# A change to a kernel

A Trainium2 kernel in raw Bass. Each change is traced through the code before it is run; then its result is given, and at the end why.

## The inputs

From the reference program:

~~~python
kernel_name = 'mk_flamingo_gated_d1_seqx_r4_4fb9d1'
~~~

The reference program's inputs, by name, type and shape:

~~~text
x: float32 [4, 1024, 256]
ctx_1024: float32 [4, 154, 256]
mask_BxS2_bk0: bool [4, 154]
g_xattn: float32 [1]
g_ffn: float32 [1]
L0_xattn_W_Q: float32 [256, 256]
L0_xattn_b_Q: float32 [256]
L0_xattn_W_K: float32 [256, 256]
L0_xattn_b_K: float32 [256]
L0_xattn_W_V: float32 [256, 256]
L0_xattn_b_V: float32 [256]
L0_xattn_W_O: float32 [256, 256]
L0_xattn_b_O: float32 [256]
L0_ffn_w_gate: int32 [768, 256]
L0_ffn_w_up: int32 [768, 256]
L0_ffn_w_down: int32 [256, 768]
~~~

## The kernel

This version passes the check below. Parts that the changes do not touch are left out, as marked.

~~~python
from contextlib import ExitStack
import concourse.bass as bass
from concourse import mybir
ALU = mybir.AluOpType
ACT = mybir.ActivationFunctionType
AX = mybir.AxisListType
F32 = mybir.dt.float32
F16 = mybir.dt.float16
I32 = mybir.dt.int32
U8 = mybir.dt.uint8
P = 128
EPS = 1e-5
WEIGHT_SCALE = 1.0 / 127.0
BATCH, SEQ, DIM = 4, 1024, 256
KEYS = 154
HEADS = 16
DH = DIM // HEADS
HIDDEN = 768
CHUNK = 512
TILES = CHUNK // P
CHUNKS = BATCH * SEQ // CHUNK
PER_BATCH = SEQ // CHUNK
DT = DIM // P
HT = HIDDEN // P
PAIRS = HEADS // 2
GROUPS = PAIRS // 2
PAIR_KEYS = 2 * KEYS
ROWS = 103
TILE_ROWS = [ROWS, ROWS, PAIR_KEYS - 2 * ROWS]
SPLIT = KEYS - ROWS
ST_PER_GROUP = 2 * len(TILE_ROWS)
ST_PER_CHUNK = GROUPS * ST_PER_GROUP
# ... lines 33 to 44 stand in the diff
    out_rows = out.rearrange("b (n p) d -> p (b n) d", p=P)
    with ExitStack() as ctx:
        def sb(name, shape, dtype=F32, stack=ctx):
            return stack.enter_context(nc.sbuf_tensor(name, shape, dtype))
        def sem(name, stack=ctx):
            return stack.enter_context(nc.semaphore(name))
        x_sb = sb("x_sb", [P, CHUNKS * TILES, DIM])
        ident = sb("ident", [P, P])
        ffn_gate = sb("ffn_gate", [P, 1])
        wi_gu = sb("wi_gu", [P, DT, 2, HIDDEN], I32)
        wi_d = sb("wi_d", [P, HT, DIM], I32)
# ... lines 56 to 61 left out
        xh = sb("xh", [P, TILES, DIM])
        xh_t = sb("xh_t", [P, DT, CHUNK])
        weights_loaded = sem("weights_loaded")
        with ExitStack() as att_stack:
            attention(nc, att_stack, sb, sem, x_rows, x_sb, ident, ffn_gate, wi_gu, wi_d, stats,
# ... lines 67 to 72 left out
def first(n):
    return isinstance(n, int) and n == 0
# ... lines 75 to 83 left out
        last = dve.bn_stats(stats[:, t, :], x_sb[:, TILES * n + t, :])
# ... lines 85 to 88 left out
        last = dve.bn_aggr(mean_var[:, t, :], stats[:, t, :])
    last.then_inc(stats_done, 1)
def normalise_rows(dve, n, x_sb, xh, mean_var, rstd, pool_step, xt_psum, normed):
# ... lines 92 to 95 left out
        last = dve.tensor_scalar(xh[:, t, :], x_sb[:, TILES * n + t, :], mean_var[:, t, 0:1],
                                 rstd[:, t:t + 1], ALU.subtract, ALU.mult)
    last.then_inc(normed, 1)
def attention(nc, st, sb, sem, x_rows, x_sb, ident, ffn_gate, wi_gu, wi_d, stats, mean_var, var_eps,
              eps, minus_half, rstd, xh, xh_t, weights_loaded, ctx_t, mask, g_xattn, g_ffn,
              w_q, b_q, w_k, b_k, w_v, b_v, w_o, b_o, w_gate_t, w_up_t, w_down_t):
    def a_sb(name, shape, dtype=F32):
        return sb(name, shape, dtype, st)
    def a_sem(name):
        return sem(name, st)
    wq = a_sb("wq", [P, DT, DIM])
    wk = a_sb("wk", [P, DT, DIM])
    wv = a_sb("wv", [P, DT, DIM])
    wo = a_sb("wo", [P, DT, DIM])
    bq = a_sb("bq", [P, DT])
    bk = a_sb("bk", [P, DT])
    bv = a_sb("bv", [P, DIM])
    bo = a_sb("bo", [P, DIM])
    gates = a_sb("gates", [P, 2])
    att_gate = a_sb("att_gate", [P, 1])
    ctx2 = a_sb("ctx2", [P, DT, BATCH, 2, KEYS])
    mask_u8 = a_sb("mask_u8", [P, BATCH, KEYS], U8)
    mask_f = a_sb("mask_f", [P, BATCH, KEYS])
    some_valid = a_sb("some_valid", [P, BATCH])
# ... lines 120 to 125 stand in the diff
    k_stack = a_sb("k_stack", [P, BATCH, PAIRS, PAIR_KEYS], F16)
    v_all = a_sb("v_all", [P, BATCH, PAIRS, 4, 2, DH])
    v_cur = a_sb("v_cur", [P, PAIRS, 4, 2, DH])
    v_mid = a_sb("v_mid", [P, DIM])
    head_rows = a_sb("head_rows", [P, 2])
    q_hi = a_sb("q_hi", [P, DT, CHUNK], F16)
    q_lo = a_sb("q_lo", [P, DT, CHUNK], F16)
    q_stack = a_sb("q_stack", [P, 2, PAIRS, CHUNK], F16)
    waiter = a_sb("waiter", [P, 1])
    neg_max = a_sb("neg_max", [P, TILES, HEADS])
    neg_max_t = a_sb("neg_max_t", [HEADS, CHUNK], F16)
    probs = a_sb("probs", [P, 2 * ST_PER_GROUP, CHUNK])
    ou = a_sb("ou", [P, 2, CHUNK])
    rec = a_sb("rec", [P, 2, TILES, 4])
    att = a_sb("att", [P, TILES, DIM])
    att_t = a_sb("att_t", [P, DT, CHUNK])
# ... lines 142 to 155 stand in the diff
    k_step = a_sem("k_step")
    k_split = a_sem("k_split")
# ... lines 158 to 163 stand in the diff
    pool_step = a_sem("pool_step")
    normed = a_sem("normed")
    residual_ready = a_sem("residual_ready")
    xt_psum = a_sem("xt_psum")
    xt_sb = a_sem("xt_sb")
    q_psum = a_sem("q_psum")
    q_hi_done = a_sem("q_hi_done")
    q_lo_done = a_sem("q_lo_done")
    q_stacked = a_sem("q_stacked")
    mx_psum = a_sem("mx_psum")
    mx_reduced = a_sem("mx_reduced")
    mxt_psum = a_sem("mxt_psum")
    mxt_sb = a_sem("mxt_sb")
    max_stacked = a_sem("max_stacked")
    st_psum = a_sem("st_psum")
    exp_done = a_sem("exp_done")
    v_ready = [a_sem(f"v_ready{g}") for g in range(GROUPS)]
    pv_psum = a_sem("pv_psum")
    pv_sb = a_sem("pv_sb")
    nt_psum = a_sem("nt_psum")
    rec_done = a_sem("rec_done")
    att_done = a_sem("att_done")
    at_psum = a_sem("at_psum")
# ... lines 187 to 228 stand in the diff
                for block_row, part in ((0, q_hi), (32, q_hi), (64, q_lo)):
                    for j in range(4):
                        sp.dma_start(q_stack[block_row:block_row + 32, parity, j:PAIRS:4, :],
                                     part[32 * j:32 * j + 32, :, :]).then_inc(q_stacked, 16)
            def stack_max(n, parity):
                sp.wait_ge(mxt_sb, n + 1)
                for r in range(2):
                    sp.dma_start(q_stack[MAX_ROW + r:MAX_ROW + r + 1, parity, :, :],
                                 neg_max_t[r:HEADS:2, :]).then_inc(max_stacked, 16)
            def next_v(c, b, g):
# ... lines 239 to 304 stand in the diff
            prepare(1)
            with pool.Fori(0, CHUNKS - 2) as c:
                prepare(c + 2)
        @block.scalar
# ... lines 309 to 327 stand in the diff
                    act.wait_ge(pv_psum, GROUPS * c + (i // ST_PER_GROUP - 1 + CREDIT["pv_psum"]))
                n = TILE_ROWS[i % 3]
                act.activation(probs[0:n, i % (2 * ST_PER_GROUP), :], st_bank[i % 2][0:n, :], ACT.Exp,
                               scale=EXP_SCALE).then_inc(exp_done, 1)
# ... lines 332 to 374 stand in the diff
            dve.sem_inc(mx_reduced, CREDIT["mx_reduced"])
            dve.sem_inc(x1_done, CREDIT["x1_done"])
            def chunk_stats(n):
# ... lines 378 to 403 stand in the diff
                    for b in range(2):
                        last = dve.tensor_scalar(k_f[:, t, 2 * half + b, :],
                                                 st_bank[half][:, b * KEYS:b * KEYS + KEYS], bk[:, t:t + 1],
                                                 some_valid[:, 2 * half + b:2 * half + b + 1], ALU.add, ALU.mult)
                    last.then_inc(k_step, 1)
                dve.wait_ge(k_step, 3 * t + 2)
# ... lines 410 to 452 stand in the diff
                if not first(n):
# ... lines 454 to 461 stand in the diff
                dve.wait_ge(at_psum, DT * c + CREDIT["at_psum"])
                dst = att[:, :, 4 * DH * g:4 * DH * (g + 1)].rearrange("q t (h d) -> q t h d", h=4)
                dve.tensor_tensor(dst, src[:, :, :, 0, :], rec[:, g % 2].unsqueeze(3).broadcast_to([P, TILES, 4, DH]),
                                  ALU.mult).then_inc(att_done, 1)
            def residual(c, u):
# ... lines 467 to 498 stand in the diff
        @block.tensor
        def _(pe):
            pe.sem_inc(pv_psum, CREDIT["pv_psum"])
            pe.sem_inc(nt_psum, CREDIT["nt_psum"])
# ... lines 503 to 562 stand in the diff
                last.then_inc(nt_psum, 1)
            def att_transposes(c, t):
                pe.wait_ge(att_done, GROUPS * c + 2 * t + 2)
# ... lines 566 to 583 stand in the diff
                        pe.wait_ge(k_step, half + 1)
                    for k in range(DT):
# ... lines 586 to 679 stand in the diff
        return sb(name, shape, dtype, st)
    def f_sem(name):
        return sem(name, st)
    w_gu = f_sb("w_gu", [P, DT, 2, HIDDEN])
    w_d = f_sb("w_d", [P, HT, DIM])
    waiter = f_sb("f_waiter", [P, 1])
    silu = f_sb("silu", [P, 2, CHUNK])
    hidden = f_sb("hidden", [P, 2, HT, CHUNK])
    out_gate = f_sb("out_gate", [P, 1])
    def bank(name):
        return st.enter_context(nc.psum_tensor(name, [P, 512], F32))
# ... lines 691 to 700 left out
    xt_sb = f_sem("f_xt_sb")
# ... lines 702 to 718 left out
            def chunk(c, parity):
                sp.wait_ge(y_done, 2 * c + (2 + Y_CREDIT))
                rows = bass.ds(TILES * c, TILES)
                sp.dma_start(out_rows[:, rows, :], x_sb[:, rows, :]).then_inc(stored, 16)
# ... lines 723 to 726 left out
            def chunk(n, parity):
                inverse_deviation(pool, n, stats_done, pool_step, var_eps, mean_var, eps, minus_half, rstd)
# ... lines 729 to 732 left out
            def chunk(c, parity):
                for t in range(DT):
                    act.wait_ge(xt_psum, DT * c + t + 1)
                    if not first(c) and t == 0:
                        act.wait_ge(up_psum, HT * c)
                    act.copy(xh_t[:, t, :], xt_bank[t][:, :]).then_inc(xt_sb, 1)
                for h in range(HT):
                    act.wait_ge(gate_psum, HT * c + h + 1)
                    if not (first(c) and h < 2):
                        act.wait_ge(hidden_done, HT * c + h - 1)
                    act.activation(silu[:, h % 2, :], gate_bank[h % 2][:, :], ACT.Silu).then_inc(silu_done, 1)
# ... lines 744 to 748 left out
            def chunk_stats(n):
                row_stats(dve, n, x_sb, stats, mean_var, stats_step, stats_done, normed, waiter)
            def chunk_norm(n):
                normalise_rows(dve, n, x_sb, xh, mean_var, rstd, pool_step, xt_psum, normed)
# ... lines 753 to 779 left out
            def x_transposes(n):
                pe.wait_ge(normed, n + 1)
                for t in range(DT):
                    if not first(n):
                        pe.wait_ge(xt_sb, DT * n)
                    for i in range(TILES):
                        last = pe.transpose(xt_bank[t][:, P * i:P * i + P], xh[:, i, P * t:P * t + P], ident[:])
                    last.then_inc(xt_psum, 1)
# ... lines 788 to 818 left out
def kernel(**inputs):
# ... lines 820 to 841 left out
    for name, value in laid_out.items():
        value = _np.ascontiguousarray(value)
        arrays[f"in_{name}_dram"] = value
        args.append(nc.dram_tensor(f"in_{name}_dram", value.shape, _mybir.dt.from_np(value.dtype), kind="ExternalInput").ap())
# ... lines 846 to 849 left out
~~~

## The check

Each version is built for the chip and then run in the instruction-level simulator with its race detector on. The run must end, and the outputs must be finite and agree with the reference within bounds. A version can fail by a data race, a semaphore race, a deadlock, NaN or inf, wrong values, a read of memory that it has not written, or a refusal by the build. The simulator fills memory that was never written with NaN and refuses most reads of bytes that still belong to an earlier tile.

## Change 1, to the kernel above

~~~diff
--- before.py
+++ after.py
@@ -33,12 +33,12 @@
 PV_PARTS = [(0, 0), (1, 1), (1, 0), (2, 1)]
 QK_SCALE = 16.0
 MASK_ROW = 3 * 32
-MAX_ROW = MASK_ROW + 1
-STACK_ROWS = MAX_ROW + 2
+MAX_ROW = P - 2
 MASK_ONE = 32768.0
 MAX_UNIT = 4096.0
 EXP_SCALE = 1.0 / (QK_SCALE * QK_SCALE * DH ** 0.5)
 STACK_DMAS = 3 * 4
+K_STACK_DMAS = 3 * 2 + BATCH + 3
 def flamingo_block(nc, x, ctx_t, mask, g_xattn, g_ffn, w_q, b_q, w_k, b_k, w_v, b_v, w_o, b_o,
                    w_gate_t, w_up_t, w_down_t, out):
     x_rows = x.rearrange("b (n p) d -> p (b n) d", p=P)
@@ -120,6 +120,7 @@
     mask_row = a_sb("mask_row", [P, BATCH, KEYS], F16)
     mask_ones = a_sb("mask_ones", [P, CHUNK], F16)
     unit_row = a_sb("unit_row", [P, KEYS], F16)
+    k_scratch = nc.dram_tensor("k_scratch", (2, DIM, BATCH * KEYS), F16).ap()
     k_f = a_sb("k_f", [P, DT, BATCH, KEYS])
     k_hi = a_sb("k_hi", [P, DT, BATCH, KEYS], F16)
     k_lo = a_sb("k_lo", [P, DT, BATCH, KEYS], F16)
@@ -142,14 +143,24 @@
     def bank(name):
         return st.enter_context(nc.psum_tensor(name, [P, 512], F32))
     work = [bank(f"work{i}") for i in range(2)]
-    mx_bank = [bank(f"mx_bank{i}") for i in range(2)]
+    mx_bank = [bank(f"mx_bank{i}") for i in range(3)]
     st_bank = [bank(f"st_bank{i}") for i in range(2)]
-    pv_bank = [bank(f"pv_bank{i}") for i in range(2)]
-    att_params = a_sem("att_params")
+    pv_bank = bank("pv_bank")
+    k_params = a_sem("k_params")
+    q_params = a_sem("q_params")
+    v_params = a_sem("v_params")
+    o_params = a_sem("o_params")
+    mask_loaded = a_sem("mask_loaded")
+    gate_params = a_sem("gate_params")
+    bv_loaded = a_sem("bv_loaded")
     x_first = a_sem("x_first")
+    x_second = a_sem("x_second")
     x_rest = a_sem("x_rest")
     pool_init = a_sem("pool_init")
+    zeroed = a_sem("zeroed")
     params_ready = a_sem("params_ready")
+    wo_ready = a_sem("wo_ready")
+    bo_ready = a_sem("bo_ready")
     gates_tanh = a_sem("gates_tanh")
     mask_step = a_sem("mask_step")
     k_psum = a_sem("k_psum")
@@ -158,6 +169,7 @@
     v_psum = a_sem("v_psum")
     v_step = a_sem("v_step")
     v_done = a_sem("v_done")
+    k_bounced = a_sem("k_bounced")
     k_stacked = a_sem("k_stacked")
     stats_done = a_sem("stats_done")
     stats_step = a_sem("stats_step")
@@ -187,42 +199,34 @@
     at_sb = a_sem("at_sb")
     o_psum = a_sem("o_psum")
     x1_done = a_sem("x1_done")
+    v_banks = [st_bank[0], st_bank[1], pv_bank]
     MX = TILES * PAIRS
-    CREDIT = {"mx_reduced": 2, "exp_done": 2, "pv_psum": 2, "pv_sb": 2, "nt_psum": 2, "at_psum": DT,
+    MX_STEPS = [0, 11, 22, MX]
+    CREDIT = {"mx_reduced": 3, "exp_done": 2, "pv_psum": 2, "pv_sb": 2, "nt_psum": 2, "at_psum": DT,
               "o_psum": 2, "x1_done": 2}
     def all_chunks(engine, chunk):
         with engine.Fori(0, BATCH - 1) as b:
             for j in range(PER_BATCH):
-                chunk(b * PER_BATCH + j, b, j, True, True)
+                chunk(b * PER_BATCH + j, b, j)
         for j in range(PER_BATCH):
-            chunk((BATCH - 1) * PER_BATCH + j, BATCH - 1, j, j < PER_BATCH - 1, False)
+            chunk((BATCH - 1) * PER_BATCH + j, BATCH - 1, j)
+    def peeled(b):
+        return isinstance(b, int)
     with nc.Block() as block:
         @block.sync
         def _(sp):
+            rows = lambda w: w.rearrange("(t p) n -> p t n", p=P)
+            keys_t = rows(ctx_t).rearrange("p t (b k) -> p t b k", b=BATCH)
+            sp.dma_start(wk[:], rows(w_k)).then_inc(k_params, 16)
+            for t in range(DT):
+                sp.dma_start(ctx2[:, t, :, 0, :], keys_t[:, t]).then_inc(k_params, 16)
+            sp.dma_start(bk[:], b_k).then_inc(k_params, 16)
             sp.dma_start(x_sb[:, 0:TILES, :], x_rows[:, 0:TILES, :]).then_inc(x_first, 16)
-            rows = lambda w: w.rearrange("(t p) n -> p t n", p=P)
-            wide = lambda b: b.rearrange("(a n) -> a n", a=1)
-            loads = [(ctx2[:, :, :, i, :], rows(ctx_t).rearrange("p t (b k) -> p t b k", b=BATCH)) for i in range(2)]
-            loads += [
-                (wq[:], rows(w_q)), (wk[:], rows(w_k)), (wv[:], rows(w_v)), (wo[:], rows(w_o)),
-                (bq[:], b_q), (bk[:], b_k),
-                (bv[:], wide(b_v).broadcast_to([P, DIM])), (bo[:], wide(b_o).broadcast_to([P, DIM])),
-                (gates[:, 0:1], wide(g_xattn).broadcast_to([P, 1])), (gates[:, 1:2], wide(g_ffn).broadcast_to([P, 1])),
-                (mask_u8[:], mask.unsqueeze(0).broadcast_to([P, BATCH, KEYS])),
-            ]
-            split = []
-            for dst, src in loads:
-                if len(dst.shape) == 4:
-                    split += [(dst[:, t], src[:, t]) for t in range(DT)]
-                else:
-                    split.append((dst, src))
-            for dst, src in split:
-                sp.dma_start(dst, src).then_inc(att_params, 16)
-            assert len(split) == PARAM_DMAS
-            sp.dma_start(x_sb[:, TILES:, :], x_rows[:, TILES:, :]).then_inc(x_rest, 16)
-            sp.dma_start(wi_gu[:, :, 0, :], rows(w_gate_t)).then_inc(weights_loaded, 16)
-            sp.dma_start(wi_gu[:, :, 1, :], rows(w_up_t)).then_inc(weights_loaded, 16)
-            sp.dma_start(wi_d[:], rows(w_down_t)).then_inc(weights_loaded, 16)
+            sp.dma_start(wq[:], rows(w_q)).then_inc(q_params, 16)
+            sp.dma_start(bq[:], b_q).then_inc(q_params, 16)
+            for t in range(DT):
+                sp.dma_start(ctx2[:, t, :, 1, :], keys_t[:, t]).then_inc(v_params, 16)
+            sp.dma_start(wv[:], rows(w_v)).then_inc(v_params, 16)
             def stack_q(n, parity):
                 sp.wait_ge(q_hi_done, DT * n + DT)
                 sp.wait_ge(q_lo_done, DT * n + DT)
@@ -239,66 +243,82 @@
                 sp.wait_ge(pv_psum, GROUPS * c + (g + 1 + CREDIT["pv_psum"]))
                 sp.dma_start(v_cur[0:ROWS, 2 * g:2 * g + 2, :, :, :],
                              v_all[0:ROWS, b + 1, 2 * g:2 * g + 2, :, :, :]).then_inc(v_ready[g], 16)
-            sp.wait_ge(pool_init, 5)
             sp.wait_ge(k_split, DT)
-            for block_row, part in ((0, k_hi), (32, k_lo), (64, k_hi)):
-                for t in range(DT):
-                    for j in range(4):
-                        for r in range(2):
-                            sp.dma_start(
-                                k_stack[block_row + DH * r:block_row + DH * r + DH, :, 4 * t + j,
-                                        r * KEYS:r * KEYS + KEYS],
-                                part[32 * j + DH * r:32 * j + DH * r + DH, t, :, :]).then_inc(k_stacked, 16)
-            sp.wait_ge(pool_init, 10)
-            for parity in range(2):
-                sp.dma_start(q_stack[MASK_ROW:MASK_ROW + 1, parity, :, :],
-                             mask_ones[0:1, :].unsqueeze(1).broadcast_to([1, PAIRS, CHUNK])).then_inc(k_stacked, 16)
+            for i, part in enumerate((k_hi, k_lo)):
+                sp.dma_start(k_scratch[i].rearrange("(t p) n -> p t n", p=P),
+                             part[:].rearrange("p t b k -> p t (b k)")).then_inc(k_bounced, 16)
+            sp.wait_ge(pool_init, 4)
+            sp.wait_ge(k_bounced, 32)
+            for block_row, i in ((0, 0), (32, 1), (64, 0)):
+                for r in range(2):
+                    row = block_row + DH * r
+                    sp.dma_start(k_stack[row:row + DH, :, :, r * KEYS:r * KEYS + KEYS],
+                                 k_scratch[i].rearrange("(a r d) (b k) -> r d b a k", r=2, d=DH, k=KEYS)[r]
+                                 ).then_inc(k_stacked, 16)
             sp.wait_ge(mask_step, 4)
             for b in range(BATCH):
-                for r in range(2):
-                    sp.dma_start(k_stack[MASK_ROW:MASK_ROW + 1, b, :, r * KEYS:r * KEYS + KEYS],
-                                 mask_row[0:1, b, :].unsqueeze(1).broadcast_to([1, PAIRS, KEYS])).then_inc(k_stacked, 16)
-                    sp.dma_start(k_stack[MAX_ROW + r:MAX_ROW + r + 1, b, :, r * KEYS:r * KEYS + KEYS],
-                                 unit_row[0:1, :].unsqueeze(1).broadcast_to([1, PAIRS, KEYS])).then_inc(k_stacked, 16)
+                sp.dma_start(k_stack[MASK_ROW:MASK_ROW + 1, b, :, :].rearrange("q a (r k) -> q (a r) k", r=2),
+                             mask_row[0:1, b, :].unsqueeze(1).broadcast_to([1, HEADS, KEYS])).then_inc(k_stacked, 16)
+            for r in range(2):
+                sp.dma_start(k_stack[MAX_ROW + r:MAX_ROW + r + 1, :, :, r * KEYS:r * KEYS + KEYS]
+                             .rearrange("q b a k -> q (b a) k"),
+                             unit_row[0:1, :].unsqueeze(1).broadcast_to([1, BATCH * PAIRS, KEYS])).then_inc(k_stacked, 16)
+            sp.dma_start(q_stack[MASK_ROW:MASK_ROW + 1, :, :, :].rearrange("q s a n -> q (s a) n"),
+                         mask_ones[0:1, :].unsqueeze(1).broadcast_to([1, 2 * PAIRS, CHUNK])).then_inc(k_stacked, 16)
             stack_q(0, 0)
+            sp.dma_start(x_sb[:, TILES:2 * TILES, :], x_rows[:, TILES:2 * TILES, :]).then_inc(x_second, 16)
+            sp.dma_start(wo[:], rows(w_o)).then_inc(o_params, 16)
             sp.wait_ge(v_step, 2 + 4)
             sp.wait_ge(v_done, 2)
             for g in range(GROUPS):
                 sp.dma_start(v_cur[0:ROWS, 2 * g:2 * g + 2, :, :, :],
                              v_all[0:ROWS, 0, 2 * g:2 * g + 2, :, :, :]).then_inc(v_ready[g], 16)
+            stack_q(1, 1)
             stack_max(0, 0)
-            def chunk(c, b, j, prepares, more_batches):
-                if prepares:
-                    stack_q(c + 1, 1 - j)
-                if j == PER_BATCH - 1 and more_batches:
+            sp.dma_start(x_sb[:, 2 * TILES:, :], x_rows[:, 2 * TILES:, :]).then_inc(x_rest, 16)
+            sp.dma_start(wi_gu[:, :, 0, :], rows(w_gate_t)).then_inc(weights_loaded, 16)
+            sp.dma_start(wi_gu[:, :, 1, :], rows(w_up_t)).then_inc(weights_loaded, 16)
+            sp.dma_start(wi_d[:], rows(w_down_t)).then_inc(weights_loaded, 16)
+            def chunk(c, b, j):
+                moves_v = j == PER_BATCH - 1 and not peeled(b)
+                if moves_v:
                     for g in range(GROUPS - 1):
                         next_v(c, b, g)
-                if prepares:
+                if not (peeled(b) and j == PER_BATCH - 1):
                     stack_max(c + 1, 1 - j)
-                if j == PER_BATCH - 1 and more_batches:
+                if moves_v:
                     next_v(c, b, GROUPS - 1)
+                if not peeled(b):
+                    stack_q(c + 2, j)
             all_chunks(sp, chunk)
             sp.wait_ge(weights_loaded, 48)
         @block.gpsimd
         def _(pool):
+            wide = lambda v: v.rearrange("(a n) -> a n", a=1)
+            pool.dma_start(mask_u8[:], mask.unsqueeze(0).broadcast_to([P, BATCH, KEYS])).then_inc(mask_loaded, 16)
+            pool.dma_start(gates[:, 0:1], wide(g_xattn).broadcast_to([P, 1])).then_inc(gate_params, 16)
+            pool.dma_start(gates[:, 1:2], wide(g_ffn).broadcast_to([P, 1])).then_inc(gate_params, 16)
+            pool.dma_start(bv[:], wide(b_v).broadcast_to([P, DIM])).then_inc(bv_loaded, 16)
+            pool.dma_start(bo[:], wide(b_o).broadcast_to([P, DIM])).then_inc(gate_params, 16)
             pool.memset(ident[:], 0.0).then_inc(pool_init, 1)
-            pool.memset(k_stack[:].rearrange("p b a k -> p (b a k)").bitcast(mybir.dt.uint32), 0).then_inc(pool_init, 1)
-            pool.memset(head_rows[:], 1.0).then_inc(pool_init, 1)
             pool.memset(minus_half[:], -0.5).then_inc(pool_init, 1)
             pool.memset(eps[:], EPS).then_inc(pool_init, 1)
-            pool.wait_ge(pool_init, 5)
+            pool.memset(k_stack[:].rearrange("p b a k -> p (b a k)").bitcast(mybir.dt.uint32), 0).then_inc(pool_init, 1)
+            pool.wait_ge(pool_init, 4)
             pool.affine_select(out=ident[:], in_=ident[:], compare_op=ALU.not_equal, fill=1.0, base=0,
                                pattern=[[-1, P]], channel_multiplier=1).then_inc(pool_init, 1)
+            pool.memset(head_rows[:], 1.0).then_inc(pool_init, 1)
+            pool.memset(unit_row[:], MAX_UNIT).then_inc(pool_init, 1)
+            pool.memset(mask_ones[:], MASK_ONE).then_inc(pool_init, 1)
+            pool.wait_ge(pool_init, 6)
             pool.affine_select(out=head_rows[:, 0:1], in_=head_rows[:, 0:1], compare_op=ALU.is_gt, fill=0.0,
                                base=SPLIT, pattern=[[0, 1]], channel_multiplier=-1).then_inc(pool_init, 1)
             pool.affine_select(out=head_rows[:, 1:2], in_=head_rows[:, 1:2], compare_op=ALU.is_ge, fill=0.0,
                                base=-SPLIT, pattern=[[0, 1]], channel_multiplier=1).then_inc(pool_init, 1)
-            pool.memset(unit_row[:], MAX_UNIT).then_inc(pool_init, 1)
-            pool.memset(mask_ones[:], MASK_ONE).then_inc(pool_init, 1)
             def prepare(n):
                 inverse_deviation(pool, n, stats_done, pool_step, var_eps, mean_var, eps, minus_half, rstd)
                 pool.wait_ge(normed, n + 1)
-                pool.wait_ge(params_ready, 5)
+                pool.wait_ge(bo_ready, 1)
                 rows_n = x_sb[:, bass.ds(TILES * n, TILES), :]
                 pool.tensor_tensor(rows_n, rows_n, bo[:].unsqueeze(1).broadcast_to([P, TILES, DIM]), ALU.add).then_inc(residual_ready, 1)
             prepare(0)
@@ -309,19 +329,20 @@
         def _(act):
             act.sem_inc(exp_done, CREDIT["exp_done"])
             act.sem_inc(pv_sb, CREDIT["pv_sb"])
-            act.wait_ge(att_params, 16 * PARAM_DMAS)
-            act.activation(att_gate[:], gates[:, 0:1], ACT.Tanh).then_inc(gates_tanh, 1)
-            act.activation(ffn_gate[:], gates[:, 1:2], ACT.Tanh).then_inc(gates_tanh, 1)
+            act.wait_ge(q_params, 32)
+            act.mul(wq[:], wq[:], QK_SCALE).then_inc(params_ready, 1)
+            act.mul(bq[:], bq[:], QK_SCALE).then_inc(params_ready, 1)
+            act.wait_ge(params_ready, 2)
             def xt_copy(n, t):
                 act.wait_ge(xt_psum, DT * n + t + 1)
                 if not first(n):
                     act.wait_ge(q_psum, DT * n)
-                act.copy(xh_t[:, t, :], work[t][:, :]).then_inc(xt_sb, 1)
+                act.copy(xh_t[:, t, :], work[1 - t][:, :]).then_inc(xt_sb, 1)
             def q_copy(n, t):
                 act.wait_ge(q_psum, DT * n + t + 1)
                 if not first(n):
                     act.wait_ge(q_stacked, 16 * STACK_DMAS * n)
-                act.activation(q_hi[:, t, :], work[t][:, :], ACT.Identity, bias=bq[:, t:t + 1]).then_inc(q_hi_done, 1)
+                act.activation(q_hi[:, t, :], work[1 - t][:, :], ACT.Identity, bias=bq[:, t:t + 1]).then_inc(q_hi_done, 1)
             def exp_tile(c, i):
                 act.wait_ge(st_psum, ST_PER_CHUNK * c + i + 1)
                 if i % ST_PER_GROUP == 0:
@@ -332,43 +353,41 @@
             def pv_copy(c, g):
                 act.wait_ge(pv_psum, GROUPS * c + (g + 1 + CREDIT["pv_psum"]))
                 act.wait_ge(nt_psum, GROUPS * c + (g - 1 + CREDIT["nt_psum"]))
-                act.copy(ou[:, g % 2, :], pv_bank[g % 2][:, :]).then_inc(pv_sb, 1)
+                act.copy(ou[:, g % 2, :], pv_bank[:, :]).then_inc(pv_sb, 1)
             def at_copy(c, t):
                 act.wait_ge(at_psum, DT * c + (t + 1 + CREDIT["at_psum"]))
                 act.wait_ge(o_psum, 2 * c + CREDIT["o_psum"])
                 act.copy(att_t[:, t, :], work[0][:, :]).then_inc(at_sb, 1)
-            act.mul(wq[:], wq[:], QK_SCALE).then_inc(params_ready, 1)
-            act.mul(bq[:], bq[:], QK_SCALE).then_inc(params_ready, 1)
-            act.wait_ge(params_ready, 5)
-            for t in range(DT):
-                xt_copy(0, t)
-            for t in range(DT):
-                q_copy(0, t)
-            def chunk(c, b, j, prepares, more_batches):
-                n = c + 1
-                exp_tile(c, 0)
-                if prepares:
-                    xt_copy(n, 0)
-                exp_tile(c, 1)
-                if prepares:
-                    xt_copy(n, 1)
-                exp_tile(c, 2)
-                if prepares:
-                    q_copy(n, 0)
-                exp_tile(c, 3)
-                exp_tile(c, 4)
-                if prepares:
-                    q_copy(n, 1)
-                exp_tile(c, 5)
+            def prepare_q(n):
+                for t in range(DT):
+                    xt_copy(n, t)
+                for t in range(DT):
+                    q_copy(n, t)
+            prepare_q(0)
+            act.wait_ge(gate_params, 48)
+            act.wait_ge(o_params, 16)
+            act.activation(att_gate[:], gates[:, 0:1], ACT.Tanh).then_inc(gates_tanh, 1)
+            act.activation(ffn_gate[:], gates[:, 1:2], ACT.Tanh).then_inc(gates_tanh, 1)
+            act.wait_ge(gates_tanh, 2)
+            act.activation(wo[:], wo[:], ACT.Copy, scale=att_gate[:, 0:1]).then_inc(wo_ready, 1)
+            act.activation(bo[:], bo[:], ACT.Copy, scale=att_gate[:, 0:1]).then_inc(bo_ready, 1)
+            prepare_q(1)
+            for i in range(ST_PER_GROUP):
+                exp_tile(0, i)
+            def chunk(c, b, j):
                 for g in range(1, GROUPS):
                     for i in range(ST_PER_GROUP):
                         exp_tile(c, ST_PER_GROUP * g + i)
                         if i == 3:
                             pv_copy(c, g - 1)
-                    if g == 3:
-                        at_copy(c, 0)
+                at_copy(c, 0)
                 pv_copy(c, GROUPS - 1)
+                if not peeled(b):
+                    prepare_q(c + 2)
                 at_copy(c, 1)
+                if not (peeled(b) and j == PER_BATCH - 1):
+                    for i in range(ST_PER_GROUP):
+                        exp_tile(c + 1, i)
             all_chunks(act, chunk)
         @block.vector
         def _(dve):
@@ -378,26 +397,19 @@
                 row_stats(dve, n, x_sb, stats, mean_var, stats_step, stats_done, normed, waiter)
             def chunk_norm(n):
                 normalise_rows(dve, n, x_sb, xh, mean_var, rstd, pool_step, xt_psum, normed)
-            dve.wait_ge(x_first, 16)
-            chunk_stats(0)
-            chunk_norm(0)
-            dve.wait_ge(att_params, 16 * PARAM_DMAS)
-            dve.tensor_scalar(wk[:], wk[:], QK_SCALE, None, ALU.mult).then_inc(params_ready, 1)
-            dve.tensor_scalar(bk[:], bk[:], QK_SCALE, None, ALU.mult).then_inc(params_ready, 1)
-            dve.wait_ge(gates_tanh, 2)
-            dve.tensor_scalar(wo[:], wo[:], att_gate[:, 0:1], None, ALU.mult).then_inc(v_step, 1)
-            dve.tensor_scalar(bo[:], bo[:], att_gate[:, 0:1], None, ALU.mult).then_inc(params_ready, 1)
-            dve.wait_ge(params_ready, 5)
+            dve.memset(q_stack[96:P, :, :, :].rearrange("p s a n -> p (s a n)").bitcast(mybir.dt.uint32), 0).then_inc(zeroed, 1)
+            dve.wait_ge(mask_loaded, 16)
             dve.tensor_copy(mask_f[:], mask_u8[:]).then_inc(mask_step, 1)
             dve.wait_ge(mask_step, 1)
             dve.tensor_reduce(some_valid[:], mask_f[:], AX.X, ALU.min).then_inc(mask_step, 1)
             dve.wait_ge(mask_step, 2)
-            dve.tensor_scalar(some_valid[:], some_valid[:], -1.0, 1.0, ALU.mult, ALU.add).then_inc(mask_step, 1)
+            dve.tensor_scalar(some_valid[:], some_valid[:], -QK_SCALE, QK_SCALE, ALU.mult, ALU.add).then_inc(mask_step, 1)
             dve.wait_ge(mask_step, 3)
             for b in range(BATCH):
-                last = dve.tensor_scalar(mask_row[:, b, :], mask_f[:, b, :], some_valid[:, b:b + 1], -MASK_ONE,
-                                         ALU.mult, ALU.mult)
+                last = dve.tensor_scalar(mask_row[:, b, :], mask_f[:, b, :], some_valid[:, b:b + 1],
+                                         -MASK_ONE / QK_SCALE, ALU.mult, ALU.mult)
             last.then_inc(mask_step, 1)
+            dve.wait_ge(k_params, 64)
             for t in range(DT):
                 for half in range(2):
                     dve.wait_ge(k_psum, 2 * t + half + 1)
@@ -410,43 +422,46 @@
                 dve.tensor_copy(k_hi[:, t], k_f[:, t]).then_inc(k_step, 1)
                 dve.wait_ge(k_step, 3 * t + 3)
                 dve.tensor_tensor(k_lo[:, t], k_f[:, t], k_hi[:, t], ALU.subtract).then_inc(k_split, 1)
+            dve.wait_ge(x_first, 16)
+            chunk_stats(0)
+            chunk_norm(0)
             def q_low(n, t):
                 dve.wait_ge(q_hi_done, DT * n + t + 1)
                 if not first(n):
                     dve.wait_ge(q_stacked, 16 * STACK_DMAS * n)
-                dve.scalar_tensor_tensor(q_lo[:, t, :], work[t][:, :], bq[:, t:t + 1], q_hi[:, t, :],
+                dve.scalar_tensor_tensor(q_lo[:, t, :], work[1 - t][:, :], bq[:, t:t + 1], q_hi[:, t, :],
                                          ALU.add, ALU.subtract).then_inc(q_lo_done, 1)
-            for t in range(DT):
-                q_low(0, t)
-            dve.wait_ge(x_rest, 16)
-            chunk_stats(1)
-            chunk_norm(1)
             dve.memset(v_all[:, :, :, :, 1, :], 1.0)
             dve.memset(v_all[96:P, :, :, 3, 0, :], 0.0).then_inc(v_step, 1)
-            dve.wait_ge(v_step, 2)
+            dve.memset(v_cur[96:P, :, :, :, :], 0.0).then_inc(zeroed, 1)
+            for t in range(DT):
+                q_low(0, t)
+            dve.memset(probs[96:P, :, :].rearrange("p s n -> p (s n)"), 0.0).then_inc(zeroed, 1)
+            dve.wait_ge(x_second, 16)
+            chunk_stats(1)
+            dve.wait_ge(v_step, 1)
             dve.wait_ge(pool_init, 10)
+            dve.wait_ge(bv_loaded, 16)
             bv_heads = bv[:].rearrange("p (a r d) -> p a r d", r=2, d=DH)
-            for b in range(BATCH):
+            def v_of_batch(b):
                 for part, (tile, r) in enumerate(PV_PARTS):
                     m = TILE_ROWS[tile]
-                    if part != 2:
-                        dve.wait_ge(v_psum, 3 * b + tile + 1)
-                    src = st_bank[tile % 2] if tile < 2 else pv_bank[0]
+                    dve.wait_ge(v_psum, 3 * b + tile + 1)
+                    src = v_banks[tile]
                     heads = src[0:m, 0:DIM].rearrange("p (a r d) -> p a r d", r=2, d=DH)[:, :, r, :]
                     dve.tensor_tensor(v_all[0:m, b, :, part, 0, :], heads, bv_heads[0:m, :, r, :],
                                       ALU.add).then_inc(v_step, 1)
                     if tile == 1:
-                        dve.wait_ge(v_step, 4 * b + part + 3)
+                        dve.wait_ge(v_step, 4 * b + part + 2)
                         both = v_all[0:m, b, :, part, :, :]
                         dve.tensor_scalar(both, both, head_rows[0:m, r:r + 1], None, ALU.mult).then_inc(v_done, 1)
-            def max_tile(n, t, p):
-                m = PAIRS * t + p
-                if m == 0:
-                    if not first(n):
-                        dve.wait_ge(mxt_psum, n)
+            def max_tile(n, m):
+                t, p = divmod(m, PAIRS)
+                if m == 0 and not first(n):
+                    dve.wait_ge(mxt_psum, n)
                 dve.wait_ge(mx_psum, MX * n + m + 1)
                 dve.tensor_reduce(neg_max[:, t, 2 * p:2 * p + 2],
-                                  mx_bank[m % 2][:, 0:PAIR_KEYS].rearrange("q (r k) -> q r k", r=2),
+                                  mx_bank[m % 3][:, 0:PAIR_KEYS].rearrange("q (r k) -> q r k", r=2),
                                   AX.X, ALU.max, negate=True).then_inc(mx_reduced, 1)
             def max_copy(n):
                 dve.wait_ge(mxt_psum, n + 1)
@@ -454,8 +469,8 @@
                     dve.wait_ge(max_stacked, 16 * 2 * n)
                 dve.tensor_scalar(neg_max_t[:, :], work[0][0:HEADS, :], 1.0 / MAX_UNIT, None,
                                   ALU.mult).then_inc(mxt_sb, 1)
-            def normalise(c, g, bank_of):
-                src = bank_of[:, :].rearrange("q (t h e d) -> q t h e d", t=TILES, h=4, e=2)
+            def normalise(c, g):
+                src = work[g % 2 if g < 2 else 1][:, :].rearrange("q (t h e d) -> q t h e d", t=TILES, h=4, e=2)
                 dve.wait_ge(nt_psum, GROUPS * c + (g + 1 + CREDIT["nt_psum"]))
                 dve.reciprocal(rec[:, g % 2], src[:, :, :, 1, 0]).then_inc(rec_done, 1)
                 dve.wait_ge(rec_done, GROUPS * c + g + 1)
@@ -467,32 +482,37 @@
                 dve.wait_ge(o_psum, 2 * c + (u + 1 + CREDIT["o_psum"]))
                 dve.wait_ge(residual_ready, c + 1)
                 rows = x_sb[:, bass.ds(TILES * c + 2 * u, 2), :]
-                dve.tensor_tensor(rows, rows, work[1 - u][:, :].rearrange("q (t d) -> q t d", t=2),
+                dve.tensor_tensor(rows, rows, work[u][:, :].rearrange("q (t d) -> q t d", t=2),
                                   ALU.add).then_inc(x1_done, 1)
-            for t in range(TILES):
-                for p in range(PAIRS):
-                    max_tile(0, t, p)
+            v_of_batch(0)
+            chunk_norm(1)
+            for b in range(1, BATCH):
+                v_of_batch(b)
+            for t in range(DT):
+                q_low(1, t)
+            for m in range(MX):
+                max_tile(0, m)
             max_copy(0)
-            def chunk(c, b, j, prepares, more_batches):
-                n = c + 1
-                if prepares:
+            dve.wait_ge(x_rest, 16)
+            def chunk(c, b, j):
+                last_chunk = peeled(b) and j == PER_BATCH - 1
+                if not peeled(b):
+                    chunk_stats(c + 2)
+                for g in range(1, GROUPS):
+                    if not last_chunk:
+                        for m in range(MX_STEPS[g - 1], MX_STEPS[g]):
+                            max_tile(c + 1, m)
+                    if g == 1 and not peeled(b):
+                        chunk_norm(c + 2)
+                    if g >= 2:
+                        normalise(c, g - 2)
+                normalise(c, 2)
+                if not last_chunk:
+                    max_copy(c + 1)
+                if not peeled(b):
                     for t in range(DT):
-                        q_low(n, t)
-                if more_batches:
-                    chunk_stats(c + 2)
-                    chunk_norm(c + 2)
-                for g in range(1, GROUPS):
-                    if prepares:
-                        for p in range(PAIRS):
-                            max_tile(n, g - 1, p)
-                    if g >= 2:
-                        normalise(c, g - 2, work[(g - 2) % 2])
-                normalise(c, 2, work[1])
-                if prepares:
-                    for p in range(PAIRS):
-                        max_tile(n, TILES - 1, p)
-                    max_copy(n)
-                normalise(c, 3, work[1])
+                        q_low(c + 2, t)
+                normalise(c, 3)
                 for u in range(2):
                     residual(c, u)
             all_chunks(dve, chunk)
@@ -503,60 +523,57 @@
             pe.sem_inc(at_psum, CREDIT["at_psum"])
             pe.sem_inc(o_psum, CREDIT["o_psum"])
             def x_transposes(n, t):
+                bank_of = work[1 - t]
                 if t == 0:
                     pe.wait_ge(normed, n + 1)
-                if isinstance(n, int) and n == 0:
-                    pass
-                else:
-                    pe.wait_ge(x1_done, 2 * n + ((2 if t == 0 else 1) - 4 + CREDIT["x1_done"]))
                 for i in range(TILES):
-                    last = pe.transpose(work[t][:, P * i:P * i + P], xh[:, i, P * t:P * t + P], ident[:])
+                    last = pe.transpose(bank_of[:, P * i:P * i + P], xh[:, i, P * t:P * t + P], ident[:])
                 last.then_inc(xt_psum, 1)
             def q_project(n, t):
                 pe.wait_ge(xt_sb, DT * n + DT)
                 for k in range(DT):
-                    last = pe.matmul(work[t][:, :], wq[:, k, P * t:P * t + P], xh_t[:, k, :],
+                    last = pe.matmul(work[1 - t][:, :], wq[:, k, P * t:P * t + P], xh_t[:, k, :],
                                      start=(k == 0), stop=(k == DT - 1))
                 last.then_inc(q_psum, 1)
-            def max_scores(n, b, parity, t, p):
-                m = PAIRS * t + p
+            def max_scores(n, b, parity, m):
+                t, p = divmod(m, PAIRS)
                 if m == 0:
                     pe.wait_ge(q_stacked, 16 * STACK_DMAS * (n + 1))
-                pe.wait_ge(mx_reduced, MX * n + (m - 1 + CREDIT["mx_reduced"]))
-                pe.matmul(mx_bank[m % 2][:, 0:PAIR_KEYS], q_stack[0:MAX_ROW, parity, p, P * t:P * t + P],
+                before = m - 3 if m >= 3 else (MX - 2, MX - 1, MX - 3)[m] - MX
+                pe.wait_ge(mx_reduced, MX * n + (before + 1 + CREDIT["mx_reduced"]))
+                pe.matmul(mx_bank[m % 3][:, 0:PAIR_KEYS], q_stack[0:MAX_ROW, parity, p, P * t:P * t + P],
                           k_stack[0:MAX_ROW, b, p, :], start=True, stop=True).then_inc(mx_psum, 1)
             def max_transposes(n):
-                pe.wait_ge(mx_reduced, MX * n + MX + CREDIT["mx_reduced"])
+                pe.wait_ge(mx_reduced, MX * n + (MX + CREDIT["mx_reduced"]))
                 for i in range(TILES):
                     last = pe.transpose(work[0][0:HEADS, P * i:P * i + P], neg_max[:, i, :], ident[:])
                 last.then_inc(mxt_psum, 1)
             def scores(c, b, parity, i):
                 if i == 0:
                     pe.wait_ge(max_stacked, 16 * 2 * (c + 1))
-                g, tile = i // ST_PER_GROUP, i % 3
-                p = i // 3
+                tile, p = i % 3, i // 3
                 m = TILE_ROWS[tile]
                 pe.wait_ge(exp_done, ST_PER_CHUNK * c + (i - 1 + CREDIT["exp_done"]))
-                pe.matmul(st_bank[i % 2][0:m, :], k_stack[0:STACK_ROWS, b, p, ROWS * tile:ROWS * tile + m],
-                          q_stack[0:STACK_ROWS, parity, p, :], start=True, stop=True).then_inc(st_psum, 1)
+                pe.matmul(st_bank[i % 2][0:m, :], k_stack[:, b, p, ROWS * tile:ROWS * tile + m],
+                          q_stack[:, parity, p, :], start=True, stop=True).then_inc(st_psum, 1)
             def values(c, b, g, second):
                 if not second:
                     pe.wait_ge(exp_done, ST_PER_CHUNK * c + (ST_PER_GROUP * (g + 1) + CREDIT["exp_done"]))
                     pe.wait_ge(v_ready[g], 16 * b + 16)
-                    pe.wait_ge(pv_sb, GROUPS * c + (g - 1 + CREDIT["pv_sb"]))
+                    pe.wait_ge(pv_sb, GROUPS * c + (g + CREDIT["pv_sb"]))
                 for p in range(2):
                     for part in (2 * second, 2 * second + 1):
                         tile, r = PV_PARTS[part]
-                        m = TILE_ROWS[tile]
                         at = 32 * (2 * p + r)
                         last = pe.matmul(
-                            pv_bank[g % 2][at:at + 32, :],
-                            v_cur[0:m, 2 * g + p, part, :, :].rearrange("k e d -> k (e d)"),
-                            probs[0:m, (ST_PER_GROUP * g + 3 * p + tile) % (2 * ST_PER_GROUP), :],
+                            pv_bank[at:at + 32, :],
+                            v_cur[:, 2 * g + p, part, :, :].rearrange("k e d -> k (e d)"),
+                            probs[:, (ST_PER_GROUP * g + 3 * p + tile) % (2 * ST_PER_GROUP), :],
                             start=not second, stop=bool(second))
                 if second:
                     last.then_inc(pv_psum, 1)
-            def norm_transposes(c, g, bank_of):
+            def norm_transposes(c, g):
+                bank_of = work[g % 2 if g < 2 else 1]
                 pe.wait_ge(pv_sb, GROUPS * c + (g + 1 + CREDIT["pv_sb"]))
                 for i in range(TILES):
                     last = pe.transpose(bank_of[:, P * i:P * i + P], ou[:, g % 2, P * i:P * i + P], ident[:])
@@ -566,18 +583,26 @@
                 for i in range(TILES):
                     last = pe.transpose(work[0][:, P * i:P * i + P], att[:, i, P * t:P * t + P], ident[:])
                 last.then_inc(at_psum, 1)
-            def out_project(c, u):
-                if u == 0:
+            def out_project(c, u, i):
+                if u == 0 and i == 0:
                     pe.wait_ge(at_sb, DT * c + DT)
-                for i in range(2):
+                for k in range(DT):
+                    q0 = P * (2 * u + i)
+                    last = pe.matmul(work[u][:, DIM * i:DIM * i + DIM], att_t[:, k, q0:q0 + P],
+                                     wo[:, k, :], start=(k == 0), stop=(k == DT - 1))
+                if i == 1:
+                    last.then_inc(o_psum, 1)
+            def v_project(b):
+                for tile in range(3):
+                    m = TILE_ROWS[tile]
+                    if b:
+                        pe.wait_ge(v_step, 1 + 4 * (b - 1) + (1, 3, 4)[tile])
+                    keys = ctx2[:, :, b, :, :].rearrange("p t r k -> p t (r k)")
                     for k in range(DT):
-                        q0 = P * (2 * u + i)
-                        last = pe.matmul(work[1 - u][:, DIM * i:DIM * i + DIM], att_t[:, k, q0:q0 + P],
-                                         wo[:, k, :], start=(k == 0), stop=(k == DT - 1))
-                last.then_inc(o_psum, 1)
-            pe.wait_ge(att_params, 16 * PARAM_DMAS)
-            pe.wait_ge(params_ready, 5)
-            pe.wait_ge(pool_init, 10)
+                        last = pe.matmul(v_banks[tile][0:m, 0:DIM], keys[:, k, ROWS * tile:ROWS * tile + m], wv[:, k, :],
+                                         start=(k == 0), stop=(k == DT - 1))
+                    last.then_inc(v_psum, 1)
+            pe.wait_ge(k_params, 64)
             for t in range(DT):
                 for half in range(2):
                     if t:
@@ -586,94 +611,85 @@
                         last = pe.matmul(st_bank[half][:, 0:PAIR_KEYS], wk[:, k, P * t:P * t + P],
                                          ctx2[:, k, 2 * half:2 * half + 2, 0, :], start=(k == 0), stop=(k == DT - 1))
                     last.then_inc(k_psum, 1)
+            pe.wait_ge(pool_init, 5)
             for t in range(DT):
                 x_transposes(0, t)
+            pe.wait_ge(params_ready, 2)
             for t in range(DT):
                 q_project(0, t)
-            pe.wait_ge(k_split, DT)
-            for b in range(BATCH):
-                for tile in range(3):
-                    m = TILE_ROWS[tile]
-                    dst = st_bank[tile % 2] if tile < 2 else pv_bank[0]
-                    if b:
-                        pe.wait_ge(v_step, 2 + 4 * (b - 1) + (1, 3, 4)[tile])
-                    keys = ctx2[:, :, b, :, :].rearrange("p t r k -> p t (r k)")
-                    for k in range(DT):
-                        last = pe.matmul(dst[0:m, 0:DIM], keys[:, k, ROWS * tile:ROWS * tile + m], wv[:, k, :],
-                                         start=(k == 0), stop=(k == DT - 1))
-                    last.then_inc(v_psum, 1)
+            pe.wait_ge(v_params, 48)
+            v_project(0)
+            pe.wait_ge(q_lo_done, DT)
+            for t in range(DT):
+                x_transposes(1, t)
+            for b in range(1, BATCH):
+                v_project(b)
+            for t in range(DT):
+                q_project(1, t)
             pe.wait_ge(k_stacked, 16 * K_STACK_DMAS)
-            for t in range(TILES):
-                for p in range(PAIRS):
-                    max_scores(0, 0, 0, t, p)
-            pe.wait_ge(q_lo_done, 1)
+            pe.wait_ge(zeroed, 3)
+            pe.wait_ge(v_step, 1 + 4 * BATCH)
+            for m in range(MX):
+                max_scores(0, 0, 0, m)
+            pe.wait_ge(q_lo_done, 2 * DT)
             max_transposes(0)
+            for i in range(ST_PER_GROUP):
+                scores(0, 0, 0, i)
             pe.wait_ge(mxt_sb, 1)
-            pe.wait_ge(q_lo_done, DT)
-            pe.wait_ge(v_step, 2 + 4 * BATCH)
-            def chunk(c, b, j, prepares, more_batches):
+            pe.wait_ge(wo_ready, 1)
+            def chunk(c, b, j):
                 n, nb, nj = c + 1, (b if j == 0 else b + 1), 1 - j
-                def maxes(t, first, last):
-                    if prepares:
-                        for p in range(first, last):
-                            max_scores(n, nb, nj, t, p)
-                scores(c, b, j, 0)
-                if prepares:
-                    x_transposes(n, 0)
-                scores(c, b, j, 1)
-                if prepares:
-                    x_transposes(n, 1)
-                scores(c, b, j, 2)
-                if prepares:
-                    q_project(n, 0)
-                scores(c, b, j, 3)
-                scores(c, b, j, 4)
-                if prepares:
-                    q_project(n, 1)
-                scores(c, b, j, 5)
+                last_chunk = peeled(b) and j == PER_BATCH - 1
                 for g in range(1, GROUPS):
                     i = ST_PER_GROUP * g
+                    m0, m1 = MX_STEPS[g - 1], MX_STEPS[g]
+                    order = list(range(m0, m1))
+                    def maxes(count):
+                        for _ in range(count):
+                            if order and not last_chunk:
+                                max_scores(n, nb, nj, order.pop(0))
                     for s in range(2):
                         scores(c, b, j, i + 2 * s)
-                        maxes(g - 1, 2 * s, 2 * s + 1)
+                        maxes(2)
                         scores(c, b, j, i + 2 * s + 1)
-                        maxes(g - 1, 2 * s + 1, 2 * s + 2)
+                        maxes(1)
                         values(c, b, g - 1, s)
                     scores(c, b, j, i + 4)
-                    maxes(g - 1, 4, 5)
+                    maxes(2)
                     scores(c, b, j, i + 5)
-                    maxes(g - 1, 5, PAIRS)
-                    if g == 2:
-                        if prepares:
-                            pe.wait_ge(q_lo_done, DT * n + 1)
-                        else:
-                            pe.wait_ge(x1_done, 2 * c + CREDIT["x1_done"])
-                        norm_transposes(c, 0, work[0])
-                    if g == 3:
-                        if prepares:
-                            pe.wait_ge(q_lo_done, DT * n + 2)
-                        norm_transposes(c, 1, work[1])
-                        att_transposes(c, 0)
-                pe.wait_ge(att_done, GROUPS * c + 2)
-                norm_transposes(c, 2, work[1])
-                maxes(TILES - 1, 0, PAIRS)
+                    maxes(MX)
+                    if g >= 2:
+                        pe.wait_ge(x1_done, 2 * c + (g - 3 + CREDIT["x1_done"]))
+                        norm_transposes(c, g - 2)
+                att_transposes(c, 0)
+                norm_transposes(c, 2)
                 values(c, b, GROUPS - 1, 0)
-                values(c, b, GROUPS - 1, 1)
-                if prepares:
+                if not last_chunk:
                     pe.wait_ge(at_sb, DT * c + 1)
                     max_transposes(n)
+                values(c, b, GROUPS - 1, 1)
                 pe.wait_ge(att_done, GROUPS * c + 3)
-                norm_transposes(c, 3, work[1])
-                if prepares:
+                if not peeled(b):
+                    x_transposes(c + 2, 0)
+                    pe.wait_ge(mxt_sb, n + 1)
+                    x_transposes(c + 2, 1)
+                    q_project(c + 2, 0)
+                    q_project(c + 2, 1)
+                    pe.wait_ge(q_lo_done, DT * (c + 2) + 1)
+                norm_transposes(c, 3)
+                if not peeled(b):
+                    pe.wait_ge(q_lo_done, DT * (c + 2) + 2)
+                elif not last_chunk:
                     pe.wait_ge(mxt_sb, n + 1)
                 else:
                     pe.wait_ge(at_sb, DT * c + 1)
                 att_transposes(c, 1)
-                out_project(c, 0)
-                out_project(c, 1)
+                for i in range(ST_PER_GROUP):
+                    if not last_chunk:
+                        scores(n, nb, nj, i)
+                    if 1 <= i <= 4:
+                        out_project(c, (i - 1) // 2, (i - 1) % 2)
             all_chunks(pe, chunk)
-PARAM_DMAS = 15
-K_STACK_DMAS = 3 * DT * 4 * 2 + 2 + 4 * BATCH
 def feed_forward(nc, st, sb, sem, out_rows, x_sb, ident, ffn_gate, wi_gu, wi_d, stats, mean_var,
                  var_eps, eps, minus_half, rstd, xh, xh_t, weights_loaded):
     def f_sb(name, shape, dtype=F32):
~~~

### Trace

1. Hunks in order.
   - Constants: `MAX_ROW = P - 2` = 126, `STACK_ROWS` goes, `K_STACK_DMAS` = 13.
   - DRAM `k_scratch` is new.
   - PSUM: three `mx_bank`, one `pv_bank`.
   - Semaphores: `att_params` is split into seven, plus `x_second`, `zeroed`, `wo_ready`, `bo_ready`, `k_bounced`.
   - SP: load order changes, k goes through `k_scratch`, mask, unit and ones rows are copied with fewer DMAs, and chunk c stacks q for c+2.
   - Pool: broadcast loads, reordered memsets, `prepare` waits on `bo_ready`.
   - ACT: q scaling, tanh, `wo`/`bo` scaling, `prepare_q`, score tiles of group 0 moved to the end of a chunk.
   - DVE: zero memsets, mask and k first, max tiles on three banks, work banks swapped.
   - PE: matching reorder, full 128-row contractions, `v_project`, split `out_project`.

2. PSUM space: 2 work + 3 mx + 2 st + 1 pv = 8 banks of [P, 512] fp32, 2 KiB each. That fills the 8 banks exactly. `a_sb` gains no tensor in the printed lines, and `k_scratch` is DRAM.

3. `k_stacked` count: 3 × 2 copies from scratch, 4 mask rows, 2 unit rows, 1 ones row, so 13. PE waits for 16 × 13, which agrees. `k_params`: wk, two ctx2, bk = 64, as waited. `v_params`: two ctx2, wv = 48. `gate_params`: two gates and bo = 48. `q_params`: 32. All are waited for in full.

4. Scratch bounce: can the read of `k_scratch` precede its write? Two DMAs each add 16 to `k_bounced`, and SP waits for 32 before the first scratch read. The Trainium skill (DMA: Bandwidth & Descriptors) says order between DMAs comes only from the completion semaphore, and that wait is present. The scratch row index is 32a + 16r + d, so `(a r d)` matches head pairs. The destination is [16, 4, 8, 154] and the source `d b a k` has the same shape.

5. `pool_init` order after the change, by value reached: ident 1, minus_half 2, eps 3, k_stack 4, ident select 5, head_rows 6, `pool.memset(unit_row[:], MAX_UNIT)` 7, `pool.memset(mask_ones[:], MASK_ONE)` 8, selects 9 and 10. Who reads the last two rows, and behind which wait? SP reads them in
   `unit_row[0:1, :].unsqueeze(1).broadcast_to([1, BATCH * PAIRS, KEYS])`
   and in
   `mask_ones[0:1, :].unsqueeze(1).broadcast_to([1, 2 * PAIRS, CHUNK])`.
   SP's printed waits before them are `k_split` 2, `pool_init` 4, `k_bounced` 32 and `mask_step` 4. The removed lines held `sp.wait_ge(pool_init, 10)` before the ones-row copy. Value 4 covers the `k_stack` memset only. Directly, nothing covers values 7 and 8.

6. Is there an indirect edge?
   - `mask_step` 4 comes from DVE, whose earlier waits are `mask_loaded` 16 and its own steps. The mask DMA was issued by Pool before any memset, so its completion says nothing of the memsets.
   - `k_split` comes from DVE after `k_params` 64 and `k_psum`. Those matmuls on PE follow `pe.wait_ge(k_params, 64)`, while `pe.wait_ge(pool_init, 5)` stands after them and reaches only 5 anyway.
   - `k_bounced` comes from SP's own DMAs, which read DVE output.
   - DVE's `pool_init` 10 wait stands later, in front of `v_of_batch`, and SP's unit and ones copies do not wait on anything after it.

   No chain leads from increments 7 or 8 to these two DMAs. The writes of `unit_row` and `mask_ones` and their reads by SP are unordered.

7. How would it look in time? The k_stack memset covers 4·8·308·2 = 19712 bytes per partition, 4928 words. The small memsets follow soon after, while SP spends two rounds of DMA completion on the bounce. The data may well be written in time, so an early read is not assured. The missing edge stays, and the race detector is on. An order by usual duration is not an order.

8. Zeroing of `q_stack[96:P]`: does the ones-row DMA at partition 96 race it? The DVE memset stands before the mask work on the same strict FIFO queue, and SP waits for `mask_step` 4. PE also waits for `zeroed` 3 before `max_scores`. This target is ordered; its source in step 5 is not.

9. Full contraction, `k_stack[:, b, p, ...]` with 128 rows: rows 97 to 125 are zero in both operands, and rows 126 and 127 are unit rows against the max rows. `probs[96:P]` and `v_cur[96:P]` are zeroed, with `zeroed` 3 waited for by PE before the first score, so exp comes later. Tile 2 writes 102 rows and its slots keep i % 3, so row 102 stays zero. `v_cur` rows 96 to 102 are rewritten by DMA after `v_step` 6, which DVE reaches after that memset.

10. The removed `pe.wait_ge(k_split, DT)`: may `v_project(0)` overwrite `st_bank` while DVE reads k? PE first passes `normed` 1 in `x_transposes(0, 0)`, and DVE issues `chunk_norm(0)` behind both k splits. The edge exists.

11. v counts: `v_step` is 1 after the memsets. For b = 0, part 1 waits for 0 + 1 + 2 = 3, the value after part 1. For b = 1, PE waits for 1 + (1, 3, 4), that is 2, 4, 5, the reads that free the three banks. The end value is 17, as `1 + 4 * BATCH`.

12. Start-up cycle: Pool's `prepare(0)` waits for `bo_ready`, ACT for `o_params`, SP issues wo after `stack_q(0, 0)`, which needs q of chunk 0, which needs `normed` 1. Pool supplies the rstd of chunk 0 before its `bo_ready` wait. The chain ends. `chunk_norm(1)` then needs Pool's second round, after `bo_ready`, and DVE holds nothing ACT or SP needs for it.

13. mx rotation, MX = 32: tile m waits for the reduce of m − 3. For m = 0, 1, 2 the earlier tiles are 30, 31, 29, with 30 % 3 = 0, 31 % 3 = 1, 29 % 3 = 2. For n = 0, m = 1 the wait is 0 − 1 + 1 + 3 = 3, which the credit meets.

14. Weighing: capacity, counts, the start-up and bank reuse examined hold. The fault is SP reading `unit_row` and `mask_ones` behind `pool_init` 4 although they are complete at 7 and 8. It exists on every schedule as a missing edge. An early read is only possible. The forecast is a data race report on `unit_row` first, with `mask_ones` behind it.

Verdict before the run: it fails with a data race (chance of passing: 7 in 100).

### Result

The version failed with a data race.

~~~text
RaceCondition: Single-core race (core 0)
READ(unit_row) without proper synchronization with prior op WRITE(unit_row) which is Pool instruction #17, but this READ is only synchronized with Pool instructions through #13. The current op is SDMA packets on HWDGE queue of SP (qSPDynamicHW) engines 0,1,2,3,4,5,6,7,8,9,10,11,12,13,14,15 (#22 on engine 0).
Prior Instruction I-245 :  PL Memset out=[dt.float16@unit_row_set:[[154, 128], [1, 154]]] mode=Const constant=27648  update:S[pool_init]++1
Current Instruction I-78 :  SP DMACopy out=[dt.float16@k_stack_set+1241856:[[9856, 1], [308, 32], [1, 154]]] in=[dt.float16@unit_row_set:[[154, 1], [0, 32], [1, 154]]] queue=qSPDynamicHW mode=Copy oob_is_err=True cce_op=AluOpType.bypass single_packet=False ant_dge_precooked=False  update:S[k_stacked]+=16
~~~

## Trying a fix

Steps 5 and 6 found it: the message's `READ(unit_row)` is SP's unit-row copy, covered through Pool #13, the `k_stack` memset at value 4, while the write is #17, value 7. One wait before that copy also covers `mask_ones`, value 8.

~~~diff
--- before.py
+++ after.py
@@ -260,4 +260,5 @@
                 sp.dma_start(k_stack[MASK_ROW:MASK_ROW + 1, b, :, :].rearrange("q a (r k) -> q (a r) k", r=2),
                              mask_row[0:1, b, :].unsqueeze(1).broadcast_to([1, HEADS, KEYS])).then_inc(k_stacked, 16)
+            sp.wait_ge(pool_init, 10)
             for r in range(2):
                 sp.dma_start(k_stack[MAX_ROW + r:MAX_ROW + r + 1, :, :, r * KEYS:r * KEYS + KEYS]
~~~

Value 10 covers both row memsets and is the full count of `pool_init`, so no uncounted increment can race the wait. Pool reaches it from its own memsets and selects, without needing SP, so no deadlock is added, and no DMA count changes. The risk is a second fault behind the stopped run, in the reordered chunks or the left-out lines. The bank and credit waits recounted there hold, so passing is likelier than not. Chance of passing: 77 in 100.

The patched version passed the check.

The run confirms that the wait closes the reported race and that no second fault stops the simulator; the patched version was not run on a chip. The patch cures the fault for both rows. `pool_init` 10 orders slightly more than needed: 8 covers the two memsets, and 9 and 10 are the `head_rows` selects. It gives up the overlap of these copies with those selects; it puts back a `pool_init` 10 wait that the change had removed, and the rest of the change stands.

## Why change 1 failed

A read of what another engine wrote needs a wait, direct or through a chain of waits, that cannot pass before the write is complete. The rule comes from the message and from the Trainium skill (Trainium Architecture — The Big Picture), by which engines run in parallel and synchronize only through semaphores. Before the change, `sp.wait_ge(pool_init, 10)` stood ahead of both copies, where `unit_row` was increment 9 and `mask_ones` 10. A chip has the same gap: a DMA running early would copy stale bytes into the score operand. Whether timing would hide this is not run.

The trace in hindsight. The forecast was right. Steps 5 and 6 decided it: the increments were numbered, then every other wait of SP was traced back and found to carry no later Pool order. `unit_row` came first, as step 14 expected.

Step 5 says "Value 4 covers the `k_stack` memset only". It covers four memsets: ident, minus_half, eps and `k_stack`.

Step 7 says "SP spends two rounds of DMA completion on the bounce". Both writes are issued and one `sp.wait_ge(k_bounced, 32)` covers them. The scratch reads are not waited for there. The finding does not rest on either.

The `mask_ones` race named beside it follows from the same missing edge in the failing version, though no run reported it; the patched version's `pool_init` 10 orders it.

To carry over. When a change reorders one engine's writes that share a counting semaphore, or lowers or drops a consumer's wait, renumber the increments and check that the writer of each operand lies at or below the value waited for, or is ordered before the read by another chain of waits.
